# A change to a kernel

A Trainium2 kernel in raw Bass. Each change is traced through the code before it is run; then its result is given, and at the end why.

## The inputs

From the reference program:

~~~python
kernel_name = 'mk_seq_preln_d2_jaxref_r4_0e266a'
~~~

The reference program's inputs, by name, type and shape:

~~~text
L0_attn_x: float32 [1, 4096, 256]
L0_attn_Wk: float32 [64, 256]
L0_attn_Wv: float32 [64, 256]
L0_attn_Wq: float32 [64, 256]
L0_attn_fast_alpha: float32 []
L0_attn_slow_alpha: float32 []
L0_attn_nm_w1: float32 [128, 64]
L0_attn_nm_b1: float32 [128]
L0_attn_nm_w2: float32 [64, 128]
L0_attn_nm_b2: float32 [64]
L0_attn_ir_w1: float32 [64, 256]
L0_attn_ir_b1: float32 [64]
L0_attn_ir_w2: float32 [1, 64]
L0_attn_ir_b2: float32 [1]
L0_attn_pw: float32 [3, 256]
L0_attn_Wo: float32 [256, 64]
L0_attn_norm_w: float32 [64]
L0_ffn_w_router: float32 [256, 8]
L0_ffn_w1: float32 [8, 256, 1024]
L0_ffn_b1: float32 [8, 1024]
L0_ffn_w2: float32 [8, 1024, 256]
L0_ffn_b2: float32 [8, 256]
L1_attn_time_decay: float32 [256]
L1_attn_time_first: float32 [256]
L1_attn_W_tm: float32 [256, 768]
L1_attn_g1: float32 [256]
L1_attn_b1: float32 [256]
L1_attn_tmk: float32 [1, 1, 256]
L1_attn_tmv: float32 [1, 1, 256]
L1_attn_tmr: float32 [1, 1, 256]
L1_attn_W_cm: float32 [256, 1024]
L1_attn_W_cp: float32 [1024, 256]
L1_attn_g2: float32 [256]
L1_attn_b2: float32 [256]
L1_attn_cmk: float32 [1, 1, 256]
L1_attn_cmr: float32 [1, 1, 256]
L1_ffn_w1_w: float32 [1024, 256]
L1_ffn_w1_s: float32 [1024]
L1_ffn_w2_w: float32 [1024, 256]
L1_ffn_w2_s: float32 [1024]
L1_ffn_h1_w: float32 [1024, 1024]
L1_ffn_h1_s: float32 [1024]
L1_ffn_h2_w: float32 [1024, 1024]
L1_ffn_h2_s: float32 [1024]
L1_ffn_w3_w: float32 [256, 1024]
L1_ffn_w3_s: float32 [256]
~~~

## The kernel

This version passes the check below. Parts that the changes do not touch are left out, as marked.

~~~python
import concourse.bass as bass
from concourse import mybir
from contextlib import ExitStack
S, D, DS, HID, NE = 4096, 256, 64, 1024, 8
CH = 128
NC = S // CH
KT = D // 128
BT = 512
NB = S // BT
CPB = BT // CH
PJ = 3 * DS + 3
LOGIT = 0.8472978603872034
LEVELS = 7
TT = 256
# ... lines 15 to 19 left out
        self.eng, self.sem, self.done, self.here, self.at = eng, sem, 0, 0, None
# ... lines 21 to 37 left out
def build(nc, A):
    fp32, f32r, i32, u32 = mybir.dt.float32, mybir.dt.float32r, mybir.dt.int32, mybir.dt.uint32
    ALU, ACT, AX = mybir.AluOpType, mybir.ActivationFunctionType, mybir.AxisListType
    ds = bass.ds
    ctx = ExitStack()
    with ctx:
        def sem(name):
            return ctx.enter_context(nc.semaphore(name))
# ... lines 46 to 50 left out
        def bank(name):
            return ctx.enter_context(nc.psum_tensor(name, [128, 512], fp32))
# ... lines 53 to 62 left out
        def sb(name, shape, dt=fp32, to=None):
            return (to or ctx).enter_context(nc.sbuf_tensor(name, shape, dt))
        def f32(ap):
            return ap.bitcast(fp32)
        ident = sb("ident", [128, 128])
        one_m = sb("one_m", [128, 128])
        slotz = sb("slotz", [128, NC, 2], i32)
        sloty = sb("sloty", [128, NC, 2], i32)
        gate1 = sb("gate1", [128, NC])
        gate2 = sb("gate2", [128, NC])
        tiles0 = sb("tiles0", [1, NE + 1], i32)
        own0 = sb("own0", [1, NE], i32)
        small = sb("small", [128, 16, NC])
# ... lines 76 to 82 left out
        CK = WORDS // (128 * NC)
        lowb = sb("lowb", [128, CK], i32)
        px = ctx.enter_context(ExitStack())
# ... lines 86 to 91 stand in the diff
        wcat = sb("wcat", [128, KT, PJ], to=pa)
        wvT = sb("wvT", [128, KT, DS], to=pa)
        ir1T = sb("ir1T", [128, KT, DS], to=pa)
        ir2T = sb("ir2T", [DS, 1], to=pa)
# ... lines 96 to 107 stand in the diff
        zt = sb("zt", [128, 2, D], to=pa)
        zT = sb("zT", [128, KT, BT], to=pa)
        vT = sb("vT", [DS, BT], to=pa)
# ... lines 111 to 115 left out
        lam = sb("lam", [128, 2], to=pa)
        rev = sb("rev", [128, 2], to=pa)
        beta = sb("beta", [128, 2], to=pa)
# ... lines 119 to 154 stand in the diff
        XL = 4
        ld_x = [sem(f"x_loaded_{n}") for n in range(XL)]
        ld_w = sem("weights_and_scalars_loaded")
# ... lines 158 to 164 left out
        sq_rdy, sq_done = sem("sqrt_wanted"), sem("sqrt_done")
# ... lines 166 to 171 left out
        po_st, gc_ps, gc_rdy, ns_rdy, nst_ps, o_rdy, ot_ps, oT_rdy, wo_ps, x1_rdy = (
            sem("partial_output_steps"), sem("gate_columns_in_psum"), sem("gate_columns_taken"), sem("ns_ready"),
            sem("ns_back_in_psum"), sem("o_ready"), sem("oT_in_psum"), sem("oT_ready"), sem("attn_out_in_psum"),
# ... lines 175 to 177 left out
        rk_rdy, rk_ps, sl_rdy, scat = sem("mask_ready"), sem("ranks_in_psum"), sem("slots_ready"), sem("rows_scattered")
        ck_ld, ck_st = [sem1(f"check_loaded_{q}") for q in range(2)], sem1("check_taken")
        assert WORDS == NC * 128 * CK
        bulk = sem("weights_copied_and_zeros_stored")
# ... lines 182 to 187 stand in the diff
        for i in range(NB + 2):
            if i >= 2:
                n_ += 1
                VE_SQ[i - 2] = n_
            if 1 <= i < NB + 1:
                n_ += 1
                RO_SQ[i - 1] = n_
        half = [slice(m * DS, (m + 1) * DS) for m in range(2)]
# ... lines 196 to 200 left out
        def _(sp):
            for n in range(XL):
                cs = slice(n * NC // XL, (n + 1) * NC // XL)
                sp.dma_start(x_tok[:, cs, :], x_tok_d[:, cs, :]).then_inc(ld_x[n], 16)
# ... lines 205 to 213 stand in the diff
            sp.wait_ge(nu_out, 2 * NB + 2)
            sp.dma_start(raw_d, A["ffn"]).then_inc(bulk, 16)
            sp.wait_ge(consts, 2)
            for d_, a0, a1 in fills:
# ... lines 218 to 223 stand in the diff
            pool.wait_ge(sl_rdy, b + 1)
            for c in range(b * CPB, (b + 1) * CPB):
# ... lines 226 to 229 left out
        def _(pool):
            go = Steps(pool, p_st)
            go(nc.gpsimd.memset(ident[:, :], 0.0))
            nc.gpsimd.memset(one_m[:, :], 1.0)
            go(nc.gpsimd.memset(tri[:, :], 1.0))
            go(nc.gpsimd.affine_select(out=ident[:, :], in_=ident[:, :], compare_op=ALU.not_equal, fill=1.0,
# ... lines 236 to 268 left out
        def _(dve):
# ... lines 270 to 273 left out
            def ln_stats():
                for c in range(NC):
                    if c % (NC // XL) == 0:
                        dve.wait_ge(ld_x[c * XL // NC], 16)
                    last = V.bn_stats(st[:, c, :], x_tok[:, c, :])
# ... lines 279 to 282 left out
                V.tensor_scalar(small[:, T0, :], mv[:, :, 1], 1e-5, None, ALU.add).then_inc(sq_rdy, 1)
            dve.sem_inc(nu_out, 2)
# ... lines 285 to 291 stand in the diff
                go(V.tensor_scalar(beta[:, m:m + 1], al, -1.0, 1.0, ALU.mult, ALU.add))
                V.memset(pw_s[:, m, 0:1], 0.0)
                go(V.tensor_tensor_scan(pw_s[:, m, 1:129], al.broadcast_to([128, 128]), ident[:, :], 0.0,
# ... lines 295 to 300 left out
            for m in range(2):
                V.tensor_copy(maskL[:, m, 0, :], B[0][:, m * 128:(m + 1) * 128])
                V.tensor_copy(lamr[half[m], :], B[1][half[m], 128 * (m + 1):128 * (m + 2)]).then_inc(mk_cp, 1)
# ... lines 304 to 310 stand in the diff
            with dve.Fori(0, NB) as b:
                for j in range(CPB):
                    c = b * CPB + j
                    dve.wait_ge(zt_free, c + 1)
                    V.tensor_scalar(zt[:, j % 2, :], row(x_tok, c), row(mv, c)[:, 0:1],
                                    small[:, RSTD, ds(c, 1)], ALU.subtract, ALU.mult).then_inc(z_rdy, 1)
# ... lines 317 to 335 left out
            last.then_inc(sq_rdy, 1)
            dve.wait_ge(sq_done, 2)
# ... lines 338 to 355 left out
            def prepare(t, p, j):
# ... lines 357 to 360 left out
                V.tensor_scalar(KQ[:, p, j, 1, :], pr[:, pj(0)], u, None, ALU.mult).then_inc(kq_rdy, 1)
            def right_side(t, p, j):
# ... lines 363 to 369 left out
                V.tensor_scalar(X[:, p, j, 0, 1, :], pr[:, pj(DS)], beta[:, 1:2], u, ALU.mult, ALU.mult).then_inc(x_rdy, 1)
# ... lines 371 to 380 left out
            def apply(t, p, n):
                for j in range(2):
# ... lines 383 to 386 left out
                    V.tensor_tensor(x_, x_, B[2 + j][:, 0:256],
                                    ALU.subtract if n == 0 else ALU.add).then_inc(ap_rdy, 1)
            def rows_w(t, p, j):
                c = t * 2 + j
                dve.wait_ge(w_ps, c + 1)
                V.tensor_tensor(Wb[:, j, :].rearrange("p (m n) -> p m n", m=2), X[:, p, j, 0, :, :],
                                B[6][:, 0:128].rearrange("p (m n) -> p m n", m=2), ALU.subtract).then_inc(w_rdy, 1)
            def new_state(t, j):
# ... lines 395 to 403 left out
                V.tensor_scalar(k_, from_fast, by(T0), None, ALU.mult).then_inc(po_st, 1)
                V.scalar_tensor_tensor(v_, from_fast, -0.5, v_, ALU.mult, ALU.add).then_inc(po_st, 1)
                dve.wait_ge(po_st, c * 5 + 1)
                V.scalar_tensor_tensor(k_, from_slow, by(T2), k_, ALU.mult, ALU.add).then_inc(po_st, 1)
# ... lines 408 to 469 left out
            V.tensor_scalar(small[:, NG_, :], small[:, UN, :], 0.1, None, ALU.mult).then_inc(rk_rdy, 1)
            go(V.tensor_scalar(seen[:, 0, :], iota8[:, 0, :], float(S // 128), None, ALU.mult))
            def blk(b):
                return slice(b * CPB, (b + 1) * CPB)
            def neurons(b):
                q = b % 2
                dve.wait_ge(gc_rdy, b + 1)
                go(V.tensor_tensor(bN, gN[:, q, :], NU[:, b * BT:(b + 1) * BT], ALU.mult))
                first = 0.0 if b == 0 else nsT[:, 1 - q, BT - 1:BT]
                V.tensor_tensor_scan(nsT[:, q, :], aN[:, q, :], bN, first, ALU.mult, ALU.add).then_inc(ns_rdy, 1)
                dve.wait_ge(ns_rdy, b + 1)
            def outputs(b):
                q = b % 2
                dve.wait_ge(nst_ps, b + 1)
                for j in range(CPB):
                    c = b * CPB + j
                    last = V.scalar_tensor_tensor(ot[:, q, j, :], B[1][:, j * DS:(j + 1) * DS], small[:, P2, c:c + 1],
                                                  PR[:, c, pj(0)], ALU.mult, ALU.add)
                last.then_inc(o_rdy, 1)
                dve.wait_ge(o_rdy, b + 1)
                go(V.tensor_tensor(ts, ot[:, q, :, :], ot[:, q, :, :], ALU.mult))
                go(V.tensor_reduce(small[:, RO, blk(b)], ts, AX.X, ALU.add))
                V.tensor_scalar(small[:, RO, blk(b)], small[:, RO, blk(b)], 1.0 / DS, 1e-6, ALU.mult,
                                ALU.add).then_inc(sq_rdy, 1)
            def residual(b, wanted):
                dve.wait_ge(sq_done, wanted)
                go(V.reciprocal(small[:, RO, blk(b)], small[:, RO, blk(b)]))
# ... lines 497 to 503 stand in the diff
                for c in range(b * CPB, (b + 1) * CPB):
                    last = V.bn_stats(st[:, c, :], x_tok[:, c, :])
# ... lines 506 to 509 left out
                V.tensor_scalar(small[:, VE, blk(b)], mv[:, blk(b), 1], 1e-5, None, ALU.add).then_inc(sq_rdy, 1)
            def norm(b, wanted):
                dve.wait_ge(sq_done, wanted)
                go(V.reciprocal(small[:, RST1, blk(b)], small[:, VE, blk(b)]))
                V.scalar_tensor_tensor(small[:, NM, blk(b)], mv[:, blk(b), 0], -1.0, small[:, RST1, blk(b)],
                                       ALU.mult, ALU.mult).then_inc(z1_rdy, 1)
            bc = lambda a: a.rearrange("p (c o) -> p c o", o=1).broadcast_to([128, CPB, NE])
            three = lambda a: a.rearrange("p (c e) -> p c e", e=NE)
            def choose(b):
# ... lines 519 to 521 left out
                for n, (src, m_) in enumerate(((LGb, M1), (lg2[:, :, :], M2))):
                    go(V.tensor_reduce(small[:, m_, blk(b)], src, AX.X, ALU.max))
                    go(V.tensor_tensor(pick[:, :, :], src, bc(small[:, m_, blk(b)]), ALU.is_equal))
                    go(V.scalar_tensor_tensor(pick[:, :, :], pick[:, :, :], -64.0, iota8[:, :, :], ALU.mult, ALU.add))
                    go(V.tensor_reduce(small[:, UN, blk(b)], pick[:, :, :], AX.X, ALU.min))
                    go(V.tensor_tensor(OH[:, blk(b), n, :], pick[:, :, :], bc(small[:, UN, blk(b)]), ALU.is_equal))
                    if n == 0:
                        go(V.scalar_tensor_tensor(lg2[:, :, :], OH[:, blk(b), 0, :], -3e38, LGb, ALU.mult, ALU.add))
                V.tensor_tensor(mask[:, :, :], OH[:, blk(b), 0, :], OH[:, blk(b), 1, :], ALU.add).then_inc(rk_rdy, 1)
            def places(b):
                dve.wait_ge(rk_ps, b + 1)
                rank = B[7][:, 64:64 + CPB * NE].rearrange("p (c o e) -> p c o e", o=1, e=NE).broadcast_to([128, CPB, 2, NE])
                go(V.tensor_tensor(rkoh[:, :, :, :], OH[:, blk(b), :, :], rank, ALU.mult))
                go(V.tensor_reduce(SF[:, blk(b), :], rkoh[:, :, :, :], AX.X, ALU.add))
# ... lines 536 to 548 stand in the diff
                    norm(i - 2, VE_SQ[i - 2])
# ... lines 550 to 555 stand in the diff
            go(V.tensor_tensor(over[:, :, :], wide,
                               thr[:, :].rearrange("p (o t) -> p o t", o=1).broadcast_to([128, NE, S // TT]), ALU.is_gt))
            go(V.tensor_reduce(cnt8[:, 3, :], over[:, :, :], AX.X, ALU.add))
            go(V.tensor_scalar(cnt8[:, 3, :], cnt8[:, 3, :], float(MIN_TILES), None, ALU.max))
            go(V.tensor_tensor_scan(cnt8[:, 2, :], one_m[:, 0:NE], cnt8[:, 3, :], 0.0, ALU.mult, ALU.add))
# ... lines 561 to 588 stand in the diff
                    A_.activation(zT[:, k, :], B[k][:, :], ACT.Copy).then_inc(zT_rdy, 1)
                act.wait_ge(ti_ps, b + 1)
                A_.activation(gT[:, :], B[5][0:DS, :], ACT.Gelu, bias=b_ir1[:, :]).then_inc(gT_rdy, 1)
                act.wait_ge(hd_ps, b + 1)
                A_.activation(hT[:, :], B[6][:, :], ACT.Gelu, bias=b_nm1[:, :]).then_inc(hd_rdy, 1)
            act.wait_ge(sq_rdy, 2)
            A_.activation(small[:, RK, :], small[:, RK, :], ACT.Sqrt)
            A_.activation(small[:, RQ, :], small[:, RQ, :], ACT.Sqrt)
            A_.activation(small[:, P0:P0 + 3, :], small[:, P0:P0 + 3, :], ACT.Exp).then_inc(sq_done, 1)
            def transposed(t, p, j):
                act.wait_ge(kqt_ps, t * 2 + (j + 1))
                A_.activation(KQT[:, p, j, 0:3, :], B[4 + j][:, 0:384].rearrange("p (a n) -> p a n", a=3),
                              ACT.Copy).then_inc(kqt_rdy, 1)
            def square(t, p, n):
                for j in range(2):
                    act.wait_ge(sq_ps, t * (2 * LEVELS - 2) + (2 * n + j + 1))
                    src = B[j][:, :].rearrange("p (a n) -> p a n", a=4)
                    if n < LEVELS - 2:
                        A_.activation(L[:, p, j, (n + 1) % 2, :, :], src, ACT.Copy).then_inc(sq_cp, 1)
                    else:
                        A_.activation(L[:, p, j, (n + 1) % 2, 1::2, :], src[:, 1::2, :], ACT.Copy).then_inc(sq_cp, 1)
            def yt(t):
                act.wait_ge(yt_ps, t + 1)
                A_.activation(YT[:, :, :], B[7][:, 0:256].rearrange("p (j n) -> p j n", j=2),
                              ACT.Copy).then_inc(yt_rdy, 1)
# ... lines 614 to 631 left out
            def gates(b):
                q = b % 2
                act.wait_ge(gc_ps, b + 1)
                if b >= 2:
                    act.wait_ge(ns_rdy, b - 1)
                A_.activation(aN[:, q, :], B[0][0:DS, :], ACT.Copy, bias=1.0, scale=-1.0)
                A_.activation(gN[:, q, :], B[0][0:DS, :], ACT.Copy).then_inc(gc_rdy, 1)
            def root(s_, b, n):
                act.wait_ge(sq_rdy, n)
                A_.activation(small[:, s_, blk(b)], small[:, s_, blk(b)], ACT.Sqrt).then_inc(sq_done, 1)
            def out_columns(b):
# ... lines 643 to 649 stand in the diff
                    last = A_.activation(Z1[:, c, :], x_tok[:, c, :], ACT.Identity, bias=small[:, NM, c:c + 1],
                                         scale=small[:, RST1, c:c + 1])
                last.then_inc(z1_rdy, 1)
            def columns(b):
                act.wait_ge(z1_ps, b + 1)
                if b >= 1:
                    act.wait_ge(lg_ps, b)
# ... lines 657 to 675 stand in the diff
        @block.tensor
        def _(pe):
            T = nc.tensor
            I_ = ident[:, :]
            pe.sem_inc(zt_free, 2)
            pe.wait_ge(mk_rdy, 2)
            for m in range(2):
                T.transpose(B[0][:, m * 128:(m + 1) * 128], maskL[:, m, 1, :], I_)
                T.matmul(B[1][:, m:m + 1], pw_s[0:1, m, 1:129], one_m[0:1, 0:1], start=True, stop=True)
# ... lines 685 to 691 stand in the diff
                    for k in range(KT):
                        last = T.transpose(B[k][:, j * CH:(j + 1) * CH], zt[:, j % 2, k * 128:(k + 1) * 128], I_)
                    last.then_inc(zt_free, 1)
# ... lines 695 to 709 left out
                T.matmul(B[6][:, :], nm1T[:, :], vT[:, :], start=True, stop=True).then_inc(hd_ps, 1)
# ... lines 711 to 714 left out
                T.matmul(B[4][0:DS, :], nm2T[:, :], hT[:, :], start=True, stop=True).then_inc(nu_ps, 1)
# ... lines 716 to 807 left out
            def gate_columns(b):
                if b == 0:
                    pe.wait_ge(rk_rdy, 1)
                else:
                    pe.wait_ge(gc_rdy, b)
                for j in range(CPB):
                    c = b * CPB + j
                    last = T.matmul(B[0][0:DS, j * CH:(j + 1) * CH], small[:, NG_, c:c + 1].broadcast_to([128, DS]), I_,
                                    start=True, stop=True)
                last.then_inc(gc_ps, 1)
            def neuron_back(b):
                pe.wait_ge(ns_rdy, b + 1)
                if b >= 1:
                    pe.wait_ge(o_rdy, b)
                for j in range(CPB):
                    last = T.matmul(B[1][:, j * DS:(j + 1) * DS], nsT[:, b % 2, j * CH:(j + 1) * CH], ident[0:DS, 0:DS],
                                    start=True, stop=True)
                last.then_inc(nst_ps, 1)
            def output(b):
# ... lines 827 to 840 stand in the diff
                pe.wait_ge(z1_rdy, 2 * b + 2)
                if b >= 1:
                    pe.wait_ge(z1T_rdy, b)
                for j in range(CPB):
                    for k in range(KT):
                        last = T.transpose(B[5 + k][:, j * CH:(j + 1) * CH], Z1[:, b * CPB + j, k * 128:(k + 1) * 128], I_)
                last.then_inc(z1_ps, 1)
            def logits(b):
                pe.wait_ge(z1T_rdy, b + 1)
                if b >= 1:
                    pe.wait_ge(sl_rdy, b)
                for j in range(CPB):
                    for k in range(KT):
                        last = T.matmul(B[7][:, j * NE:(j + 1) * NE], zT[:, k, j * CH:(j + 1) * CH], wroT[:, k, :],
                                        start=(k == 0), stop=(k == KT - 1))
                last.then_inc(lg_ps, 1)
            def ranks(b):
                pe.wait_ge(rk_rdy, b + 2)
                out = lambda c: B[7][:, 64 + c * NE:64 + CPB * NE].rearrange("p (c e) -> p c e", e=NE)
                T.matmul(out(0), tri[:, :], mask[:, :, :], start=True, stop=False)
                T.matmul(out(0), one_m[:, :], seen[:, b % 2:b % 2 + 1, :].broadcast_to([128, CPB, NE]), start=False, stop=False)
                for c in range(CPB - 1):
                    last = T.matmul(out(c + 1), one_m[:, :], mask[:, c:c + 1, :].broadcast_to([128, CPB - 1 - c, NE]),
                                    start=False, stop=c == CPB - 2)
# ... lines 865 to 883 stand in the diff
        pa.close()
        pb = ctx.enter_context(ExitStack())
# ... lines 886 to 893 stand in the diff
        b2s = sb("b2s", [128, NE, D], to=pb)
        xg = sb("xg", [128, 2, D], to=pb)
        xT = [sb(f"xT{h}", [128, KT, TT], f32r, to=pb) for h in "hl"]
# ... lines 897 to 904 stand in the diff
                                                    sem("down_in_psum"), sem("y_ready"), sem("y_stored"))
        hs_free = sem("h_pair_read")
# ... lines 907 to 923 left out
        def _(sp):
            sp.dma_start(b1s[:, :], A["b1T"]).then_inc(eb_ld, 16)
            for e in range(NE):
                sp.dma_start(b2s[:, e, :], A["b2"][e:e + 1, :].broadcast_to([128, D])).then_inc(eb_ld, 16)
            def weights(e):
                sp.wait_ge(ew_free, e + 1)
                sp.dma_start(st1[:, :, :], w1_d[e]).then_inc(ew_ld, 16)
                sp.dma_start(st2[:, :, :], w2_d[e]).then_inc(ew_ld, 16)
            def rows(e, t0, i):
# ... lines 933 to 939 stand in the diff
                own = sp.value_load(own0[0:1, e:e + 1], min_val=MIN_TILES, max_val=S // TT)
                rows(e, t0, 0)
                if e + 1 < NE:
                    weights(e + 1)
# ... lines 944 to 947 left out
            sp.dma_start(xg[:, :, :], z1_d[0:TT, :].rearrange("(j p) d -> p j d", p=128)).then_inc(xg_ld, 16)
        @block.gpsimd
        def _(pool):
            go = Steps(pool, p_st2)
            scatter(pool, NB - 1)
            def split(e, q):
                pool.wait_ge(ew_ld, e * 32 + 32)
                pool.wait_ge(ex_done, e + 1)
# ... lines 956 to 959 left out
                nc.gpsimd.tensor_tensor(w2s[q][1][:, :, :], st2[:, :, :], f32(w2s[q][0][:, :, :]),
                                        ALU.subtract).then_inc(ew_rdy, 1)
                pool.wait_ge(ew_rdy, e + 1)
                pool.sem_inc(ew_free, 1)
# ... lines 964 to 966 left out
        def _(pe):
            T = nc.tensor
            pe.sem_inc(xt_ps, 1)
            pe.sem_inc(ex_done, 2)
# ... lines 971 to 977 left out
            def up(e, t):
                pe.wait_ge(ew_rdy, e + 1)
# ... lines 980 to 1000 left out
            def step(e, t, before, start):
                up(e, t)
                rows_T(t + 1)
                if not start:
                    down(before, t)
                    if before < e:
                        pe.drain().then_inc(ex_done, 1)
# ... lines 1008 to 1037 left out
        def _(dve):
# ... lines 1039 to 1042 left out
            dve.sem_inc(ew_free, 1)
            go = steps.on(dve)
            for e in range(1):
                dve.wait_ge(ew_ld, e * 32 + 32)
                for st_, w in ((st1, w1s[e]), (st2, w2s[e])):
                    go(V.tensor_copy(w[0][:, :, :], st_[:, :, :]))
                V.tensor_tensor(w1s[e][1][:, :, :], st1[:, :, :], f32(w1s[e][0][:, :, :]), ALU.subtract)
# ... lines 1050 to 1055 stand in the diff
                src = B[4][:, :].rearrange("p (k n) -> p k n", k=KT)
                V.tensor_copy(xT[0][:, :, :], src).then_inc(x_st, 1)
                dve.wait_ge(x_st, n + 1)
                V.tensor_tensor(xT[1][:, :, :], src, f32(xT[0][:, :, :]), ALU.subtract).then_inc(xT_rdy, 1)
            def y(e, n):
                dve.wait_ge(y_out, n * 16 + 16)
                for j in range(2):
                    dve.wait_ge(dn_ps, n * 2 + (j + 1))
                    V.tensor_tensor(yt[:, j, :], B[5 + j][:, 0:D], b2s[:, e, :], ALU.add).then_inc(y_rdy, 1)
            def step(e, t, before, start):
                rows_split(t + 1)
                for m in range(0, KH, 2):
# ... lines 1068 to 1077 left out
                    V.tensor_tensor(hs[1][:, m:m + 2, :], h32[:, m:m + 2, :], f32(hs[0][:, m:m + 2, :]),
                                    ALU.subtract).then_inc(h_rdy, 1)
# ... lines 1080 to 1086 left out
        KH = HID // 128
# ... lines 1088 to 1132 left out
        def _(sp):
            for n, v in enumerate(("time_decay", "time_first", "tmk", "tmv", "tmr", "g1", "b1v", "g2", "b2v", "cmk", "cmr")):
                sp.dma_start(vec[:, n, :], A[v]).then_inc(v_ld, 16)
            sp.dma_start(wst, byk(A["W_tm"])).then_inc(wt_ld, 16)
            sp.dma_start(tmr_, A["tm"].rearrange("(o n) -> o n", o=1).broadcast_to([128, 3 * D])).then_inc(wt_ld, 16)
# ... lines 1138 to 1143 left out
        def _(pool):
            P = nc.gpsimd
            def gather(c):
                for n, g in enumerate((g1, g2)):
                    pool.indirect_dma_start(g[:, c % NG, :], None, ym_d,
                                            bass.IndirectOffsetOnAxis(sloty[:, c, n:n + 1].bitcast(u32), 0)).then_inc(g_ld[c % NG], 16)
            for c in range(NG):
                gather(c)
            pool.dma_start(cst[:, :].rearrange("p (k n) -> p k n", k=KT), byk(A["W_cm"])).then_inc(cw_ld, 16)
# ... lines 1153 to 1155 left out
            for n, w in enumerate((wcm, wcp)):
# ... lines 1157 to 1160 left out
                P.tensor_tensor(flat[1], cst[:, :], f32(flat[0]), ALU.subtract).then_inc(cw_rdy, 1)
                pool.wait_ge(cw_rdy, n + 1)
                if n == 0:
                    pool.dma_start(cst[:, :].rearrange("p (k n) -> p k n", k=KH),
                                   A["W_cp"].rearrange("(k p) n -> p k n", p=128)).then_inc(cw_ld, 16)
        VE1, R1, VE2, R2, NM1, NM2 = 0, 1, 2, 3, 4, 5
        @block.vector
        def _(dve):
# ... lines 1169 to 1184 left out
            V.tensor_tensor(wtm[1][:, :, :], wst, f32(wtm[0][:, :, :]), ALU.subtract).then_inc(wts_rdy, 1)
# ... lines 1186 to 1190 left out
            def variances(b):
# ... lines 1192 to 1210 left out
                V.tensor_scalar(small[:, VE2, cs], small[:, VE2, cs], 1e-5, None, ALU.add).then_inc(sq_rdy, 1)
            def scales(b):
                cs = slice(b * CPB, (b + 1) * CPB)
                dve.wait_ge(sq_done, SQ + b + 1)
# ... lines 1215 to 1220 left out
            def low_part(b):
                dve.wait_ge(a3_hi, b + 1)
                V.tensor_tensor(a3s[1][:, :, :], a3[:, :, :], f32(a3s[0][:, :, :]), ALU.subtract).then_inc(a3_rdy, 1)
            def exponents(b):
# ... lines 1225 to 1231 left out
                V.tensor_tensor(E0, prev(MX), now(MX), ALU.subtract).then_inc(e_rdy, 1)
                V.tensor_tensor(E1, K_, now(MX), ALU.subtract).then_inc(e_rdy, 1)
# ... lines 1234 to 1295 left out
        def _(act):
# ... lines 1297 to 1302 left out
            def roots(b):
                act.wait_ge(sq_rdy, SQ + b + 1)
                cs = slice(b * CPB, (b + 1) * CPB)
                A_.activation(small[:, VE1, cs], small[:, VE1, cs], ACT.Sqrt)
                A_.activation(small[:, VE2, cs], small[:, VE2, cs], ACT.Sqrt).then_inc(sq_done, 1)
# ... lines 1308 to 1317 left out
            def inner(b):
# ... lines 1319 to 1326 left out
                A_.activation(a3s[0][:, :, :], a3[:, :, :], ACT.Copy).then_inc(a3_hi, 1)
            def columns(b):
                p = b % 2
                if b >= 2:
                    act.wait_ge(xa_rdy, b - 1)
                for k in range(KT):
                    if b == 0:
                        A_.activation(Z2[:, 0, k, 0:1], B[2 + k][:, 0:1], ACT.Copy)
                    A_.activation(Z2[:, p, k, 1:BT + 1], B[2 + k][:, :], ACT.Copy)
                if b >= 1:
                    last = A_.activation(Z2[:, p, :, 0:1], Z2[:, 1 - p, :, BT:BT + 1], ACT.Copy)
                else:
                    last = A_.activation(sc8[:, 4:5], sc8[:, 3:4], ACT.Copy)
                last.then_inc(zt_rdy, 1)
                act.wait_ge(xt_ps2, b + 1)
                for k in range(KT):
                    last = A_.activation(x2T[:, p, k, :], B[k][:, :], ACT.Copy)
                last.then_inc(xT_cp, 1)
# ... lines 1345 to 1350 left out
            def gates(b):
                act.wait_ge(km_ps, b * 3 + 3)
                for k in range(KT):
                    last = A_.activation(kvr[:, b % 2, 2, k, :], B[k][:, :], ACT.Sigmoid)
                last.then_inc(km_out, 1)
# ... lines 1356 to 1364 left out
            def weights(b):
                act.wait_ge(mn_rdy, b + 1)
                A_.activation(tmp[:, 4, :, :], tmp[:, 4, :, :], ACT.Exp, scale=-1.0)
                A_.activation(tmp[:, 3, :, :], tmp[:, 3, :, :], ACT.Exp).then_inc(mn_exp, 1)
# ... lines 1369 to 1402 left out
        def _(pe):
            T = nc.tensor
# ... lines 1405 to 1450 left out
        KH = HID // 128
# ... lines 1452 to 1475 left out
        def _(sp):
            xa, sx, x3 = byk(xa_d), byk(sx_d), byk(x3_d)
            def load(b, q, first=False):
                sp.dma_start(IN[:, q, 0, :, :], xa[:, :, ds(b * BT, BT)]).then_inc(cin_ld[q], 16)
                if first:
                    sp.dma_start(IN[:, q, 1, :, 1:BT], xa[:, :, 0:BT - 1]).then_inc(cin_ld[q], 16)
                    with nc.allow_non_contiguous_dma(reason="one column of 256 channels"):
                        sp.dma_start(IN[:, q, 1, :, 0:1], xa[:, :, S - 1:S]).then_inc(cin_ld[q], 16)
# ... lines 1484 to 1506 left out
        def _(dve):
# ... lines 1508 to 1513 left out
            def centre(b, q):
                dve.wait_ge(mean_ps, b + 1)
                V.tensor_tensor(IN[:, q, 0, :, :], IN[:, q, 0, :, :], one(B[0][:, :]), ALU.subtract).then_inc(xc_rdy, 1)
            def scale(b, q):
# ... lines 1518 to 1532 left out
                V.tensor_tensor(XNs[1][:, :, :], XN[:, :, :], f32(XNs[0][:, :, :]), ALU.subtract).then_inc(xn_rdy, 1)
            def low(b, m):
                i = m // 2
                dve.wait_ge(kk_hi, b * (KH // 2) + (i + 1))
                V.tensor_tensor(kh[1][:, m:m + 2, :], kq[:, i % 2, :, :], f32(kh[0][:, m:m + 2, :]),
                                ALU.subtract).then_inc(kk_rdy, 1)
# ... lines 1539 to 1586 left out
        def _(act):
# ... lines 1588 to 1591 left out
            def gate(b, q, first=False):
# ... lines 1593 to 1597 left out
                A_.activation(XNs[0][:, :, :], XN[:, :, :], ACT.Copy).then_inc(xn_hi, 1)
# ... lines 1599 to 1603 left out
            def turn(b, q, more=True):
                for m in range(0, KH, 2):
                    act.wait_ge(kq_sq, b * (KH // 2) + (m // 2 + 1))
                    A_.activation(kh[0][:, m:m + 2, :], kq[:, (m // 2) % 2, :, :], ACT.Copy).then_inc(kk_hi, 1)
# ... lines 1608 to 1678 left out
        fw_ld = {n: sem("ffn_loaded_" + n) for n in ("w1", "h1", "h2", "w3")}
# ... lines 1680 to 1692 left out
        def _(sp):
            sp.wait_ge(bulk, BULK)
            sp.dma_start(scl[:, :], A["scales"]).then_inc(sc_ld, 16)
# ... lines 1696 to 1700 left out
            def store(b):
                sp.wait_ge(o_rdy2, b + 1)
                sp.dma_start(byk(A["out"])[:, :, ds(b * BT, BT)], outb[:, :, :]).then_inc(o_out, 16)
# ... lines 1704 to 1712 left out
        def _(dve):
# ... lines 1714 to 1723 left out
            def split(dst, m):
                src = gq[:, m % 4:m % 4 + 2, :]
                go(V.tensor_copy(dst[0][:, m:m + 2, :], src))
                V.tensor_tensor(dst[1][:, m:m + 2, :], src, f32(dst[0][:, m:m + 2, :]), ALU.subtract).then_inc(h_spl, 1)
            def centre(b, q):
                dve.wait_ge(m2_ps, b + 1)
                V.tensor_tensor(xc[:, :, :], x3i[:, q, :, :], one(B[0][:, :]), ALU.subtract).then_inc(c2_rdy, 1)
            def scale(b):
# ... lines 1732 to 1735 left out
                V.tensor_tensor(fT[1][:, :, :], xc[:, :, :], f32(fT[0][:, :, :]), ALU.subtract).then_inc(f_rdy2, 1)
# ... lines 1737 to 1780 left out
        def _(act):
# ... lines 1782 to 1793 left out
            def gated(b):
                for m in range(KH):
                    act.wait_ge(bk_ps, b * (3 * KH) + (m + 1))
                    act.wait_ge(h_spl, b * HS + (2 + (m - 4) // 2 + 1))
                    A_.activation(gq[:, m % 4, :], B[2 + 2 * (m % 3)][:, :], ACT.Silu,
                                  scale=scl[:, off["w1"] + m:off["w1"] + m + 1]).then_inc(a_rdy, 1)
# ... lines 1800 to 1826 left out
        def _(pe):
            T = nc.tensor
# ... lines 1829 to 1844 left out
            def blocks(exact):
# ... lines 1846 to 1852 left out
                def gated(b):
                    pe.wait_ge(f_rdy2, b + 1)
                    pe.wait_ge(fw_ld["w1"], 32)
# ... lines 1856 to 1916 left out
def layout(I):
# ... lines 1918 to 1937 left out
    col = lambda n: g("L1_ffn_" + n).reshape(-1, 128).T
# ... lines 1939 to 1941 left out
def kernel(**inputs):
# ... lines 1943 to 1947 left out
    arrays, A = {}, {}
    for name, a in layout(inputs).items():
        arrays[f"in_{name}_dram"] = a
        A[name] = nc.dram_tensor(f"in_{name}_dram", a.shape, _mybir.dt.from_np(a.dtype), kind="ExternalInput").ap()
    A["out"] = nc.dram_tensor("out_0_dram", (D, S), _mybir.dt.float32, kind="ExternalOutput").ap()
# ... lines 1953 to 1955 left out
~~~

## The check

Each version is built for the chip and then run in the instruction-level simulator with its race detector on. The run must end, and the outputs must be finite and agree with the reference within bounds. A version can fail by a data race, a semaphore race, a deadlock, NaN or inf, wrong values, a read of memory that it has not written, or a refusal by the build. The simulator fills memory that was never written with NaN and refuses most reads of bytes that still belong to an earlier tile.

## Change 1, to the kernel above

~~~diff
--- before.py
+++ after.py
@@ -86,6 +86,13 @@
         x_tok = sb("x_tok", [128, NC, D], to=px)
         pz = ctx.enter_context(ExitStack())
         Z1 = sb("Z1", [128, NC, 256], to=pz)
+        st1 = sb("st1", [128, KT, HID], to=pz)
+        st2 = sb("st2", [128, HID // 128, D], to=pz)
+        OH = sb("OH", [128, NC, 2, NE], to=pz)
+        SF = sb("SF", [128, NC, 2], to=pz)
+        LG = sb("LG", [128, NC, NE], to=pz)
+        cnt8 = sb("cnt8", [128, 4, NE], to=pz)
+        iota8 = sb("iota8", [128, CPB, NE], to=pz)
         pa = ctx.enter_context(ExitStack())
         PR = sb("PR", [128, NC, 200], to=pa)
         NU = sb("NU", [DS, S], to=pa)
@@ -96,12 +103,12 @@
         nm1T = sb("nm1T", [DS, 2 * DS], to=pa)
         nm2T = sb("nm2T", [2 * DS, DS], to=pa)
         wroT = sb("wroT", [128, KT, NE], to=pa)
-        woT = sb("woT", [DS, D], to=pa)
-        woN = sb("woN", [DS, D], to=pa)
+        woT = sb("woT", [2 * DS, D], to=pa)
+        woN = sb("woN", [2 * DS, D], to=pa)
         b_ir1 = sb("b_ir1", [DS, 1], to=pa)
         b_nm1 = sb("b_nm1", [2 * DS, 1], to=pa)
         b_nm2 = sb("b_nm2", [DS, 1], to=pa)
-        normw = sb("normw", [DS, 1], to=pa)
+        normw = sb("normw", [2 * DS, 1], to=pa)
         scal = sb("scal", [128, 4], to=pa)
         st = sb("st", [128, NC, 6], to=pa)
         mv = sb("mv", [128, NC, 2], to=pa)
@@ -119,36 +126,33 @@
         blam = sb("blam", [128, 2], to=pa)
         alC = sb("alC", [128, 2], to=pa)
         state = sb("state", [128, 2, DS], to=pa)
-        KQ = sb("KQ", [128, 2, 2, 4, DS], to=pa)
+        st2f = st2[:, :, :].rearrange("p k d -> p (k d)")
+        KQT = st1[:, :, :].rearrange("p k n -> p (k n)").rearrange("p (a b c n) -> p a b c n", a=2, b=2, c=4)
+        KQ = st2f[:, 0:1024].rearrange("p (a b c n) -> p a b c n", a=2, b=2, c=4)
+        X = st2f[:, 1024:2048].rearrange("p (a b c d n) -> p a b c d n", a=2, b=2, c=2, d=2)
         KR = sb("KR", [128, 2, 2, 2, DS], to=pa)
-        KQT = sb("KQT", [128, 2, 2, 4, 128], to=pa)
-        X = sb("X", [128, 2, 2, 2, 2, DS], to=pa)
         L = sb("L", [128, 2, 2, 2, 4, 128], to=pa)
         QM = sb("QM", [128, 2, 2, 2, 128], to=pa)
         YT = sb("YT", [128, 2, 128], to=pa)
         lamr = sb("lamr", [128, 128], to=pa)
         Wb = sb("Wb", [128, 2, 128], to=pa)
         Lv = L[:, :, :, :, :, :].rearrange("p a b c d e -> p (a b c d e)")
+        oT2 = Lv[:, 7 * BT:7 * BT + 256].rearrange("p (q n) -> p q n", q=2)
         aN, gN, nsT = (Lv[0:DS, n * 2 * BT:(n + 1) * 2 * BT].rearrange("p (q n) -> p q n", q=2) for n in range(3))
-        bN, oT = (Lv[0:DS, 6 * BT + n * BT:7 * BT + n * BT] for n in range(2))
-        LG = sb("LG", [128, NC, NE], to=pa)
+        bN = Lv[0:DS, 6 * BT:7 * BT]
         big = sb("big", [128, NC, DS], to=pa)
         ot = big[:, 0:2 * CPB, :].rearrange("p (q c) d -> p q c d", q=2)
         ts = big[:, 2 * CPB:3 * CPB, :]
-        OH = sb("OH", [128, NC, 2, NE], to=pa)
-        SF = sb("SF", [128, NC, 2], to=pa)
         lg2 = sb("lg2", [128, CPB, NE], to=pa)
         pick = sb("pick", [128, CPB, NE], to=pa)
         mask = sb("mask", [128, CPB, NE], to=pa)
         rkoh = sb("rkoh", [128, CPB, 2, NE], to=pa)
         seen = sb("seen", [128, 2, NE], to=pa)
         iota_i = sb("iota_i", [128, CPB, NE], i32, to=pa)
-        iota8 = sb("iota8", [128, CPB, NE], to=pa)
         thr_i = sb("thr_i", [128, S // TT], i32, to=pa)
         thr = sb("thr", [128, S // TT], to=pa)
         over = sb("over", [128, NE, S // TT], to=pa)
         tri = sb("tri", [128, 128], to=pa)
-        cnt8 = sb("cnt8", [128, 4, NE], to=pa)
         ckb = sb("ckb", [128, 2, CK], i32, to=pa)
         zero = sb("zero", [128, 4 * D], to=pa)
         B = [bank(f"bank{i}") for i in range(8)]
@@ -182,6 +186,7 @@
         YF = 2 + MT_FULL
         fills = ((z1_d, 0, NE * S // 512), (ym_d, YF * TT // 512, (MT + 2) * TT // 512))
         BULK = 16 * (1 + sum(a1 - a0 for _, a0, a1 in fills))
+        ew_ld = sem("expert_weights_loaded")
         x_rdy, lq_rdy, mk_cp = sem1("right_side_ready"), sem1("decayed_q_ready"), sem1("decay_rows_ready")
         zt_free, mk_rdy, mk_ps = sem1("z_buffer_free"), sem1("masks_ready"), sem1("mask_transposes_in_psum")
         RO_SQ, VE_SQ, n_ = {}, {}, 2
@@ -205,9 +210,9 @@
             col = lambda a: a.rearrange("(p o) -> p o", o=1)
             for dst, src in ((wcat, A["wcatT"]), (wvT, A["wvT"]), (ir1T, A["ir1T"]), (wroT, A["wroT"])):
                 sp.dma_start(dst[:, :, :], src.rearrange("(k p) n -> p k n", p=128)).then_inc(ld_w, 16)
-            for dst, src in ((ir2T, A["ir2T"]), (nm1T, A["nm1T"]), (nm2T, A["nm2T"]), (woT, A["woT"]),
+            for dst, src in ((ir2T, A["ir2T"]), (nm1T, A["nm1T"]), (nm2T, A["nm2T"]), (woT[0:DS, :], A["woT"]), (woT[DS:2 * DS, :], A["woT"]),
                              (b_ir1, col(A["ir_b1"])), (b_nm1, col(A["nm_b1"])), (b_nm2, col(A["nm_b2"])),
-                             (normw, col(A["norm_w"]))):
+                             (normw[0:DS, :], col(A["norm_w"])), (normw[DS:2 * DS, :], col(A["norm_w"]))):
                 sp.dma_start(dst[:, :], src).then_inc(ld_w, 16)
             for n, a in enumerate((A["fast_alpha"], A["slow_alpha"], A["ir_b2"])):
                 sp.dma_start(scal[:, n:n + 1], a.rearrange("(o n) -> o n", o=1).broadcast_to([128, 1])).then_inc(ld_w, 16)
@@ -218,6 +223,9 @@
                 v = d_.rearrange("(a p r) d -> a p (r d)", p=128, r=4)
                 for a in range(a0, a1):
                     sp.dma_start(v[a], zero[:, :]).then_inc(bulk, 16)
+            sp.wait_ge(rk_rdy, 1)
+            sp.dma_start(st1[:, :, :], A["w1"].rearrange("e (k p) n -> e p k n", p=128)[0]).then_inc(ew_ld, 16)
+            sp.dma_start(st2[:, :, :], A["w2"].rearrange("e (k p) n -> e p k n", p=128)[0]).then_inc(ew_ld, 16)
         RSTD, RK, RQ, US, P0, P1, P2, UN, QKD, RO, IMP, T0, T1, T2, T3, RST1 = range(16)
         NG_, VE, NM, M1, M2 = IMP, RK, RQ, P0, P1
         def scatter(pool, b):
@@ -285,7 +293,7 @@
             dve.sem_inc(pj_out, 2)
             V.memset(lowb[:, :], 0).then_inc(ck_st, 2)
             ln_stats()
-            dve.wait_ge(ld_w, 16 * 15)
+            dve.wait_ge(ld_w, 16 * 17)
             dve.wait_ge(consts, 2)
             for m in range(2):
                 al = scal[:, m:m + 1]
@@ -304,7 +312,7 @@
                 go(V.tensor_copy(lam[:, m:m + 1], B[1][:, m:m + 1]))
                 V.tensor_scalar(alC[:, m:m + 1], B[1][:, 2 + m:3 + m], scal[:, m:m + 1], None, ALU.mult)
                 go(V.tensor_tensor(blam[:, m:m + 1], beta[:, m:m + 1], lam[:, m:m + 1], ALU.mult))
-            dve.wait_ge(ld_w, 16 * 15)
+            dve.wait_ge(ld_w, 16 * 17)
             go(V.tensor_scalar(woN[:, :], woT[:, :], normw[:, :], None, ALU.mult))
             dve.wait_ge(sq_done, 1)
             go(V.reciprocal(small[:, RSTD, :], small[:, T0, :]))
@@ -497,7 +505,7 @@
                 dve.wait_ge(wo_ps, b + 1)
                 for j in range(CPB):
                     c = b * CPB + j
-                    last = V.scalar_tensor_tensor(x_tok[:, c, :], B[3 + j // 2][:, (j % 2) * D:(j % 2 + 1) * D],
+                    last = V.scalar_tensor_tensor(x_tok[:, c, :], B[3 + j % 2][:, (j // 2) * D:(j // 2 + 1) * D],
                                                   small[:, RO, c:c + 1], x_tok[:, c, :], ALU.mult, ALU.add)
                 last.then_inc(x1_rdy, 1)
                 dve.wait_ge(x1_rdy, b + 1)
@@ -536,13 +544,19 @@
                 V.tensor_copy(slotz[:, blk(b), :], SF[:, blk(b), :]).then_inc(sl_rdy, 1)
                 go(V.tensor_reduce(cnt8[:, 0, :], mask[:, :, :].rearrange("p c e -> p e c"), AX.X, ALU.add))
                 go(V.tensor_tensor(seen[:, (b + 1) % 2, :], seen[:, b % 2, :], cnt8[:, 0, :], ALU.add))
+            def exponents_of_gates():
+                every = small[:, M1, :].rearrange("p (c o) -> p c o", o=1).broadcast_to([128, NC, NE])
+                V.tensor_tensor(small[:, M2, :], small[:, M2, :], small[:, M1, :], ALU.subtract)
+                V.tensor_tensor(LG[:, :, :], LG[:, :, :], every, ALU.subtract).then_inc(sq_rdy, 1)
             for i in range(NB + 4):
-                if i >= 4:
-                    places(i - 4)
                 if i < NB:
                     neurons(i)
                 if 2 <= i < NB + 2:
                     residual(i - 2, RO_SQ[i - 2])
+                if i == NB + 3:
+                    exponents_of_gates()
+                if i >= 4:
+                    places(i - 4)
                 if 1 <= i < NB + 1:
                     outputs(i - 1)
                 if 2 <= i < NB + 2:
@@ -550,6 +564,10 @@
                 if 3 <= i < NB + 3:
                     choose(i - 3)
             dve.sem_inc(rk_rdy, 1)
+            dve.wait_ge(sq_done, 3 + 2 * NB)
+            go(V.tensor_reduce(small[:, T2, :], LG[:, :, :], AX.X, ALU.add))
+            go(V.reciprocal(gate1[:, :], small[:, T2, :]))
+            V.tensor_tensor(gate2[:, :], gate1[:, :], small[:, M2, :], ALU.mult)
             dve.wait_ge(rk_ps, NB + 1)
             go(V.scalar_tensor_tensor(cnt8[:, 0, :], iota8[:, 0, :], -float(S), B[7][:, 0:NE], ALU.mult, ALU.add))
             wide = cnt8[:, 0, :].rearrange("p (e o) -> p e o", o=1).broadcast_to([128, NE, S // TT])
@@ -561,28 +579,12 @@
             V.memset(tiles0[:, 0:1], 0)
             V.tensor_copy(own0[:, :], cnt8[0:1, 3, :])
             V.tensor_copy(tiles0[0:1, 1:NE + 1], cnt8[0:1, 2, :])
-            go(V.tensor_tensor(cnt8[:, 1, :], cnt8[:, 2, :], cnt8[:, 3, :], ALU.subtract))
-            go(V.tensor_scalar(cnt8[:, 1, :], cnt8[:, 1, :], 2.0, float(TT), ALU.add, ALU.mult))
-            go(V.scalar_tensor_tensor(cnt8[:, 1, :], iota8[:, 0, :], -float(S), cnt8[:, 1, :], ALU.mult, ALU.add))
-            oh = OH[:, :, :, :].rearrange("p c n e -> p (c n) e")
-            go(V.tensor_tensor(oh, oh, cnt8[:, 1, :].rearrange("p (o e) -> p o e", o=1).broadcast_to([128, 2 * NC, NE]), ALU.mult))
-            go(V.tensor_reduce(small[:, T0:T0 + 2, :].rearrange("p a c -> p (a c)"), oh, AX.X, ALU.add))
-            sf = SF[:, :, :].rearrange("p c n -> p (c n)")
-            go(V.tensor_tensor(sf, sf, small[:, T0:T0 + 2, :].rearrange("p a c -> p (a c)"), ALU.add))
-            go(V.tensor_copy(sloty[:, :, :].rearrange("p c n -> p (c n)"), sf))
-            all_ = lambda a: a.rearrange("p (c o) -> p c o", o=1).broadcast_to([128, NC, NE])
-            go(V.tensor_tensor(small[:, M2, :], small[:, M2, :], small[:, M1, :], ALU.subtract))
-            V.tensor_tensor(LG[:, :, :], LG[:, :, :], all_(small[:, M1, :]), ALU.subtract).then_inc(sq_rdy, 1)
-            dve.wait_ge(sq_done, 3 + 2 * NB)
-            go(V.tensor_reduce(small[:, T2, :], LG[:, :, :], AX.X, ALU.add))
-            go(V.reciprocal(gate1[:, :], small[:, T2, :]))
-            go(V.tensor_tensor(gate2[:, :], gate1[:, :], small[:, M2, :], ALU.mult))
         @block.scalar
         def _(act):
             A_ = nc.scalar
             act.wait_ge(sq_rdy, 1)
             A_.activation(small[:, T0, :], small[:, T0, :], ACT.Sqrt).then_inc(sq_done, 1)
-            act.wait_ge(ld_w, 16 * 15)
+            act.wait_ge(ld_w, 16 * 17)
             with act.Fori(0, NB) as b:
                 act.wait_ge(zt_free, b * CPB + (CPB + 2))
                 for k in range(KT):
@@ -643,7 +645,7 @@
                 act.wait_ge(ot_ps, b + 1)
                 if b >= 1:
                     act.wait_ge(wo_ps, b)
-                A_.activation(oT, B[2][0:DS, :], ACT.Copy).then_inc(oT_rdy, 1)
+                A_.activation(oT2, B[2][:, 0:256].rearrange("p (q n) -> p q n", q=2), ACT.Copy).then_inc(oT_rdy, 1)
             def rows(b):
                 act.wait_ge(z1_rdy, 2 * b + 1)
                 for c in range(b * CPB, (b + 1) * CPB):
@@ -657,19 +659,19 @@
                 for k in range(KT):
                     last = A_.activation(zT[:, k, :], B[5 + k][:, :], ACT.Copy)
                 last.then_inc(z1T_rdy, 1)
+            gates(0)
             for i in range(NB + 3):
-                if i == 0:
-                    gates(0)
+                if i >= 3:
+                    columns(i - 3)
                 if i + 1 < NB:
                     gates(i + 1)
                 if 2 <= i < NB + 2:
                     root(VE, i - 2, VE_SQ[i - 2])
                 if 1 <= i < NB + 1:
+                    root(RO, i - 1, RO_SQ[i - 1])
                     out_columns(i - 1)
-                    root(RO, i - 1, RO_SQ[i - 1])
                 if 2 <= i < NB + 2:
                     rows(i - 2)
-                    columns(i - 2)
             act.wait_ge(sq_rdy, 3 + 2 * NB)
             A_.activation(small[:, M2, :], small[:, M2, :], ACT.Exp)
             A_.activation(LG[:, :, :], LG[:, :, :], ACT.Exp).then_inc(sq_done, 1)
@@ -685,7 +687,7 @@
                 T.matmul(B[1][:, 128 * (m + 1):128 * (m + 2)], one_m[0:1, :], pw_s[0:1, m, 1:129], start=True, stop=True)
                 last = T.matmul(B[1][:, 2 + m:3 + m], one_m[0:1, :], pw_s[0:1, m, 128:129], start=True, stop=True)
             last.then_inc(mk_ps, 1)
-            pe.wait_ge(ld_w, 16 * 15)
+            pe.wait_ge(ld_w, 16 * 17)
             with pe.Fori(0, NB) as b:
                 for j in range(CPB):
                     pe.wait_ge(z_rdy, b * CPB + (j + 1))
@@ -827,14 +829,17 @@
                 pe.wait_ge(o_rdy, b + 1)
                 if b >= 1:
                     pe.wait_ge(oT_rdy, b)
-                for j in range(CPB):
-                    last = T.matmul(B[2][0:DS, j * CH:(j + 1) * CH], ot[:, b % 2, j, :], I_, start=True, stop=True)
+                for j in range(0, CPB, 2):
+                    last = T.transpose(B[2][:, j * DS:j * DS + 128], ot[:, b % 2, j:j + 2, :].rearrange("p c d -> p (c d)"), I_)
                 last.then_inc(ot_ps, 1)
+                if b + 1 < NB:
+                    neuron_back(b + 1)
                 pe.wait_ge(oT_rdy, b + 1)
                 if b >= 1:
                     pe.wait_ge(x1_rdy, b)
                 for j in range(CPB):
-                    last = T.matmul(B[3 + j // 2][:, (j % 2) * D:(j % 2 + 1) * D], oT[:, j * CH:(j + 1) * CH], woN[:, :],
+                    h = half[j % 2]
+                    last = T.matmul(B[3 + j % 2][:, (j // 2) * D:(j // 2 + 1) * D], oT2[h, j // 2, :], woN[h, :],
                                     start=True, stop=True)
                 last.then_inc(wo_ps, 1)
             def z1_columns(b):
@@ -865,19 +870,19 @@
                 last.then_inc(rk_ps, 1)
             gate_columns(0)
             gate_columns(1)
-            for i in range(NB + 3):
-                if i >= 3:
+            for i in range(NB + 4):
+                if i >= 4:
+                    ranks(i - 4)
+                if 3 <= i < NB + 3:
+                    z1_columns(i - 3)
+                if i == 0:
+                    neuron_back(0)
+                if i + 2 < NB:
+                    gate_columns(i + 2)
+                if 3 <= i < NB + 3:
                     logits(i - 3)
-                if i < NB:
-                    neuron_back(i)
                 if 1 <= i < NB + 1:
                     output(i - 1)
-                if i + 2 < NB:
-                    gate_columns(i + 2)
-                if 2 <= i < NB + 2:
-                    z1_columns(i - 2)
-                if i >= 3:
-                    ranks(i - 3)
             pe.wait_ge(rk_rdy, NB + 2)
             T.matmul(B[7][:, 0:NE], one_m[:, :], seen[:, NB % 2, :], start=True, stop=True).then_inc(rk_ps, 1)
         pblk.close()
@@ -886,8 +891,6 @@
         KH = HID // 128
         w1_d = A["w1"].rearrange("e (k p) n -> e p k n", p=128)
         w2_d = A["w2"].rearrange("e (k p) n -> e p k n", p=128)
-        st1 = sb("st1", [128, KT, HID], to=pb)
-        st2 = sb("st2", [128, KH, D], to=pb)
         w1s = [[sb(f"w1_{q}{h}", [128, KT, HID], f32r, to=pb) for h in "hl"] for q in range(2)]
         w2s = [[sb(f"w2_{q}{h}", [128, KH, D], f32r, to=pb) for h in "hl"] for q in range(2)]
         b1s = sb("b1s", [128, NE * KH], to=pb)
@@ -897,8 +900,7 @@
         h32 = sb("h32", [128, KH, TT], to=pb)
         hs = [sb(f"hs{h}", [128, KH, TT], f32r, to=pb) for h in "hl"]
         yt = sb("yt", [128, 2, D], to=pb)
-        ew_ld, ew_free, ew_rdy, ex_done = (sem("expert_weights_loaded"), sem("expert_stage_free"),
-                                           sem("expert_weights_split"), sem("expert_done"))
+        ew_free, ew_rdy, ex_done = (sem("expert_stage_free"), sem("expert_weights_split"), sem("expert_done"))
         eb_ld, xg_ld, xt_ps, xT_rdy = (sem("expert_biases_loaded"), sem("rows_loaded"), sem("rows_T_in_psum"),
                                        sem("rows_T_split"))
         up_ps, h_act, h_rdy, dn_ps, y_rdy, y_out = (sem("up_in_psum"), sem("gelu_done"), sem("h_split"),
@@ -933,7 +935,6 @@
                 sp.wait_ge(xt_ps, t0 + i + 1)
                 sp.dma_start(xg[:, :, :], z1_d[ds(i * TT + e * S, TT), :].rearrange("(j p) d -> p j d", p=128))\
                   .then_inc(xg_ld, 16)
-            weights(0)
             sp.wait_ge(scat, 16 * 2 * NC)
             for e in range(NE):
                 t0 = sp.value_load(tiles0[0:1, e:e + 1], min_val=MIN_TILES * e, max_val=MT - MIN_TILES * (NE - e))
@@ -1050,6 +1051,15 @@
                 V.tensor_tensor(w2s[e][1][:, :, :], st2[:, :, :], f32(w2s[e][0][:, :, :]), ALU.subtract).then_inc(ew_rdy, 1)
                 dve.wait_ge(ew_rdy, e + 1)
                 dve.sem_inc(ew_free, 1)
+            go(V.tensor_tensor(cnt8[:, 1, :], cnt8[:, 2, :], cnt8[:, 3, :], ALU.subtract))
+            go(V.tensor_scalar(cnt8[:, 1, :], cnt8[:, 1, :], 2.0, float(TT), ALU.add, ALU.mult))
+            go(V.scalar_tensor_tensor(cnt8[:, 1, :], iota8[:, 0, :], -float(S), cnt8[:, 1, :], ALU.mult, ALU.add))
+            oh = OH[:, :, :, :].rearrange("p c n e -> p (c n) e")
+            go(V.tensor_tensor(oh, oh, cnt8[:, 1, :].rearrange("p (o e) -> p o e", o=1).broadcast_to([128, 2 * NC, NE]), ALU.mult))
+            go(V.tensor_reduce(small[:, T0:T0 + 2, :].rearrange("p a c -> p (a c)"), oh, AX.X, ALU.add))
+            sf = SF[:, :, :].rearrange("p c n -> p (c n)")
+            go(V.tensor_tensor(sf, sf, small[:, T0:T0 + 2, :].rearrange("p a c -> p (a c)"), ALU.add))
+            go(V.tensor_copy(sloty[:, :, :].rearrange("p c n -> p (c n)"), sf))
             dve.wait_ge(eb_ld, 16 * (NE + 1))
             def rows_split(n):
                 dve.wait_ge(xt_ps, n + 2)
~~~

### Trace

1. Hunks in order.
- Pools: `st1`, `st2`, `OH`, `SF`, `LG`, `cnt8`, `iota8` move to `pz`, which is opened before `pa`. `woT`, `woN`, `normw` grow to 128 partitions.
- `KQT` becomes a view of `st1`. `KQ` and `X` become views of `st2`. `oT2` replaces `oT` inside `Lv`.
- SP: two more loads on `ld_w` (15 to 17). `ew_ld` is declared early, and expert 0 weights load after `rk_rdy >= 1`.
- DVE: residual bank mapping, `exponents_of_gates`, loop order, gate reductions moved, `sloty` work moved to the next block.
- ACT: `out_columns` reads `B[2]` on 128 partitions; `columns` delayed by one trip; `root(RO)` before `out_columns`.
- PE: paired transposes, `neuron_back(b+1)` inside `output`, new loop order.
- Block two: `weights(0)` and the local `ew_ld` removed; the `sloty` work added.

2. Shapes. `st1` is KT*HID = 2048 words per partition; `KQT` is 2*2*4*128 = 2048. `st2` is 8*256 = 2048; `KQ` is 2*2*4*64 = 1024, and `X` is 2*2*2*2*64 = 1024. All fit. `oT2` occupies Lv words 3584 to 3840 of 4096 (L is 2*2*2*4*128 = 4096). `bN` is 3072 to 3584, and aN/gN/nsT take 0 to 3072. They are disjoint.

3. Space. In phase A, `st1`+`st2` (16 KiB) replace the same bytes of KQ, KQT and X (4+8+4 KiB). OH (2 KiB), SF, LG and the small ones only move. `woT`, `woN` keep their per-partition bytes, since the free size is unchanged. So phase A is level. In phase B, st1/st2 move from `pb` to `pz`, also level, plus OH 2048, SF 256, LG 1024, cnt8 128, iota8 128 bytes, about 3.5 KiB. The total cannot be formed from the printed lines. `pb` follows `pa.close()`, and `pz` stays open, since the last scatter still reads Z1.

4. The count of `ld_w`. wcat, wvT, ir1T, wroT: 4. The second list had 8 (ir2T, nm1T, nm2T, woT, three biases, normw) and now has 10. The scalars are 3. That makes 17, and every printed wait is 16*17. `woN` over 128 partitions reads `woT` and `normw`, both halves loaded. Good.

5. Are the early weight loads ordered after all users of KQT, KQ and X? SP waits `rk_rdy >= 1`. The first increment is `V.tensor_scalar(small[:, NG_, :], ... ).then_inc(rk_rdy, 1)`, on DVE after the time loop. KQT readers include PE matmuls; the last of them feed PSUM results that DVE consumed before `NG_`, provided the left-out lines 408 to 469 wait for them. `KQT[:, p, j, 0:3, :]` is written by ACT in `transposed`, ahead of those matmuls. X is read by DVE and PE, with results again taken by DVE, directly or by way of ACT's `yt`. Same-engine completion on DVE: earlier DVE reads of X and writes of KQ precede NG_, but the race detector may want them complete; completion of a later instruction on an in-order engine comes after earlier ones. The Trainium skill's PSUM page calls the VectorE queue strict FIFO. `NG_` is derived from `small[:, UN, :]`, which follows reductions that `go` awaits. The final state is also computed from X; a last-chunk PE read of KQT whose result is dropped would be a hole, but that lies in unseen lines.

6. Does anything prefetch into KQ past the end, such as `prepare(t + 1)`? Those lines are left out. DVE program order would put it before `NG_`; a PE transpose of a surplus chunk could lag. Not shown.

7. SP order. SP is in order, and the `rk_rdy` wait comes after the zero fills. The fills feed `bulk`, not a prerequisite of `rk_rdy`. No later SP work in block one is shown, so no cycle. In block two `weights(e + 1)` waits `ew_free >= e + 2`. Previously `weights(0)` waited `ew_free >= 1`, supplied by `dve.sem_inc(ew_free, 1)`. Then e=1 needs 2: DVE's sem_inc plus the one after its split. Still met. `ew_ld >= 32` for e=0 is given by the two loads. Good. `bulk` waits are unaffected.

8. PSUM in `output`. `T.transpose(B[2][:, j*64:j*64+128], ot[:, q, j:j+2, :])`: in is [128 tokens, 128], out [128, 128], columns 0:128 and 128:256. Partitions 0:64 hold channels of chunk j, 64:128 of chunk j+1. `oT2[h, j // 2, :]` with h = half[j % 2] is right. `ot` at `j:j+2` is contiguous, so the rearrange is legal.

9. Row tiles. The matmul for odd j has lhsT at partition 64 and K=64, a different row tile from even j. The Trainium skill's PSUM page warns that two row tiles may not write one bank × quadrant at once. Even j writes `B[3]`, odd j `B[4]`: j=0 B3 col 0, j=1 B4 col 0, j=2 B3 col 256, j=3 B4 col 256. The change in bank map closes this, and the residual reads `B[3 + j % 2][:, (j // 2) * D...]` identically. Each `start=True` is a single matmul, so bit clearing loses nothing.

10. PE loop, first trips. i=0: neuron_back(0) waits ns_rdy>=1, gate_columns(2) waits gc_rdy>=2. ACT: gates(0), then i=0 gates(1) (b<2, no ns wait). DVE i=0 neurons(0). gc_rdy=2 comes. i=1: gate_columns(3) waits gc_rdy 3; ACT i=1 gates(2) needs gc_ps 3 and ns_rdy 1: met. PE output(0) waits o_rdy 1; DVE i=1 neurons(1) needs gc_rdy 2, then outputs(0) needs nst_ps 1: met. Then neuron_back(1) waits ns_rdy 2, o_rdy 1: met. oT_rdy 1: ACT i=1 root(RO,0) then out_columns(0), needs sq_rdy RO_SQ[0] from outputs(0): met.

11. Trip 2. DVE: neurons(2), residual(0) needs sq_done RO_SQ[0]=3 and wo_ps 1; outputs(1) needs nst_ps 2, done in trip 1; norm(0) needs sq_done VE_SQ[0]. The numbering has VE_SQ[i-2] before RO_SQ[i-1] at i=2: VE_SQ[0]=4, RO_SQ[1]=5. DVE emits VE inside residual, then RO in outputs. ACT does root(VE,0), then root(RO,1). They agree. PE trip 2: gate_columns(4), output(1), whose out matmuls wait x1_rdy 1, from residual(0): met. `rows(0)` needs z1_rdy 1 from norm(0): met.

12. Trip 3. PE: z1_columns(0) waits z1_rdy 2 (norm plus rows): met. It precedes gate_columns(5), which waits gc_rdy 5; ACT trip 3 begins with columns(0), waiting z1_ps 1, then gates(4). Then PE logits(0) waits z1T_rdy 1: met. DVE trip 3: choose(0) needs lg_ps 1, emitted before output(2): met. neurons(3) needs gc_rdy 4, from ACT trip 2. PE trip 3 output(2) needs o_rdy 3, before choose(0) on DVE. No cycle.

13. Trip 4. PE ranks(0) waits rk_rdy 2, from choose(0). z1_columns(1) waits z1_rdy 4 and z1T_rdy 1. DVE places(0) waits rk_ps 1, after neurons(4) (gc_rdy 5, ACT trip 3) and residual(2). logits(1) waits sl_rdy 1 from places(0): met. ranks(1) in trip 5 reads `mask` and `seen[1]`, and waits rk_rdy 3 from choose(1), which follows places(0)'s `go` on seen. ACT columns(1) waits lg_ps 1 before rewriting zT. `mask` is rewritten by choose(1) after rk_ps 1 was seen. Good. B[7] is written by ranks(0) at cols 64:96 while DVE reads LG columns; rk_rdy comes after choose's reads.

14. Could PE logits(1) clear bits of ranks? ranks(0) finished its group in order first. B[0] and `gate_columns`: unchanged guard gc_rdy. B[1] in neuron_back(b+1) waits o_rdy b+1, which follows DVE's reads. nsT slot (b+1)%2: neurons(b+1) overwrites slot of b-1; PE read of b-1 is seen through nst_ps b in outputs(b-1). With DVE trip b+1: neurons(b+1) comes after outputs(b-1) of trip b. Met.

15. The tail, NB=8, trips 0 to 11. sq_rdy: before the loop 2, then 16, giving 18; `exponents_of_gates` gives 19 = 3 + 2*NB. ACT waits 19, sq_done then 19. It runs at i=11, after choose(7) at i=10. M1, M2 alias P0, P1; P1 is not P2 (outputs reads P2). LG writes are complete? LGb comes from lines 519 to 521, awaited through go. Two consecutive DVE ops: the first writes `small[:, M2, :]`, the second reads M1 and LG; no dependence. The increment on the second reaches ACT, which reads M2; FIFO completion covers it. places(7) uses OH, SF, UN not at issue: it reads no LG. ACT's trips end at i=10 with columns(7). Good.

16. places(7) and the last count. PE trip 11: ranks(7) waits rk_rdy 9 = NG_ + 8 choose. Then PE waits rk_rdy 10 = `dve.sem_inc(rk_rdy, 1)`. places ends with `go` on seen. Good. `dve.wait_ge(sq_done, 19)` follows, with ACT free of other waits. `gate2` ends without `go` before rk_ps; its reader is a later block.

17. Moved `sloty` work: it uses cnt8 rows 2 and 3, iota8, OH, SF, `small`, all in `pz` or `ctx`, alive. cnt8[2] was awaited by go. `T0, T1, RST1` names exist in the same build function. `scatter(pool, NB - 1)` reads slotz, not sloty. Its readers, `gather(c)`, sit in a later block, past `pblk`-style block end. The DVE writes T0:T0+2 of `small`; expert code shows no other use of it. DVE reaches it before rows_split, so PE and SP merely wait longer. The same engine's `T2` was used earlier; no conflict.

18. Are Z1's close and st1's use consistent? st1 is used until expert 7; the point where `pz` closes is left out, as is whether the SBUF stack order holds there. Previously `pz` closed after `pa`; `pb` is opened on top of it, and Z1 was in use by scatter in that block, so it must have outlived the block at least.

19. Weighing. Riskiest access is the early load into the KQT/KQ/X bytes, ordered by `sp.wait_ge(rk_rdy, 1)` behind DVE's consumption of the time loop; the row-tile hazard is closed by `B[3 + j % 2]`. No printed line fails; residual doubt sits in the left-out time loop and the space total. The forecast is a pass.

Verdict before the run: it passes the check (chance of passing: 77 in 100).

### Result

The version passed the check. It also gave the right result on a Trainium2 chip.

## Why change 1 passed

A near version failed with a data race:

~~~text
PsumBankConflict: PSUM bank conflict (core 0): DVE READ(bank1) and the earlier PE WRITE(bank1) both use PSUM bank 1, partitions 0-31, and nothing orders them: the earlier instruction is PE instruction #1772 and engine DVE is only synchronized with PE instructions through #1764.
Prior Instruction I-3363 :  PE Matmult out=[dt.float32@bank1_set+448:[[512, 128], [1, 64]]] in=[dt.float32@ident_set:[[128, 64], [1, 64]], dt.float32@L_set+2944:[[4096, 64], [1, 128]]] start_tensor_calc=True stop_tensor_calc=True tile_size=(64, 128) tile_position=(0, 0)  update:S[ns_back_in_psum]++1
[cut]
~~~

From that version to this one:

~~~diff
--- before.py
+++ after.py
@@ -492,5 +492,5 @@
                 for j in range(CPB):
                     c = b * CPB + j
-                    last = V.scalar_tensor_tensor(ot[:, q, j, :], B[1][:, (4 * q + j) * DS:(4 * q + j + 1) * DS], small[:, P2, c:c + 1],
+                    last = V.scalar_tensor_tensor(ot[:, q, j, :], B[1][:, j * DS:(j + 1) * DS], small[:, P2, c:c + 1],
                                                   PR[:, c, pj(0)], ALU.mult, ALU.add)
                 last.then_inc(o_rdy, 1)
@@ -819,11 +819,10 @@
                 last.then_inc(gc_ps, 1)
             def neuron_back(b):
-                q = b % 2
                 pe.wait_ge(ns_rdy, b + 1)
-                if b >= 2:
-                    pe.wait_ge(o_rdy, b - 1)
+                if b >= 1:
+                    pe.wait_ge(o_rdy, b)
                 for j in range(CPB):
-                    last = T.matmul(B[1][:, (4 * q + j) * DS:(4 * q + j + 1) * DS], nsT[:, q, j * CH:(j + 1) * CH],
-                                    ident[0:DS, 0:DS], start=True, stop=True)
+                    last = T.matmul(B[1][:, j * DS:(j + 1) * DS], nsT[:, b % 2, j * CH:(j + 1) * CH], ident[0:DS, 0:DS],
+                                    start=True, stop=True)
                 last.then_inc(nst_ps, 1)
             def output(b):
@@ -834,4 +833,6 @@
                     last = T.transpose(B[2][:, j * DS:j * DS + 128], ot[:, b % 2, j:j + 2, :].rearrange("p c d -> p (c d)"), I_)
                 last.then_inc(ot_ps, 1)
+                if b + 1 < NB:
+                    neuron_back(b + 1)
                 pe.wait_ge(oT_rdy, b + 1)
                 if b >= 1:
@@ -853,5 +854,5 @@
                 pe.wait_ge(z1T_rdy, b + 1)
                 if b >= 1:
-                    pe.wait_ge(rk_rdy, b + 1)
+                    pe.wait_ge(sl_rdy, b)
                 for j in range(CPB):
                     for k in range(KT):
@@ -875,6 +876,6 @@
                 if 3 <= i < NB + 3:
                     z1_columns(i - 3)
-                if i < NB:
-                    neuron_back(i)
+                if i == 0:
+                    neuron_back(0)
                 if i + 2 < NB:
                     gate_columns(i + 2)
~~~

The place most easily broken is PSUM bank 1. `neuron_back(b)` writes it from TensorE, and `outputs(b-1)` reads it on VectorE through `B[1][:, j * DS:(j + 1) * DS]`. This version moves the call into `output(b)`, as `neuron_back(b + 1)`. What keeps it right is `if b >= 1: pe.wait_ge(o_rdy, b)`: `last.then_inc(o_rdy, 1)` follows the four reads, so no write of the next block starts before the last block has been read.

The near version split the bank into two column halves with `(4 * q + j) * DS` and waited only for `o_rdy` at `b - 1`. `neuron_back(i)` then ran while `outputs(i - 1)` could still be reading the other half. The message's PE write at `bank1+448` is (4·1+3)·64, the last matmul of an odd block. The DVE side is cut; likely it is `outputs` of the even block before it.

The deciding rule is in the message and in the Trainium skill's PSUM page: two engines must be ordered by bank and quadrant, and disjoint columns do not help. By that page the overlap raises an error on the chip; no chip run of the near version is shown.

With every block in the same columns of bank 1, calling `neuron_back(i)` ahead of `output(i - 1)` would hold the PE until `outputs(i - 1)` had read. Placing it after the transposes costs no extra wait, since `output(b)` has already waited for `o_rdy` at `b + 1`.

The trace in hindsight. Step 14 decided it: `neuron_back(b+1) waits o_rdy b+1, which follows DVE's reads`, the wait whose weaker form raced in the near version. Step 9 closed the row-tile hazard with `B[3 + j % 2]`, and steps 10 to 13 found no cycle.

Steps 5 and 6 rested on the left-out time loop, step 3 on an unformed space total, and step 18 on the unseen close of `pz`. The pass settles these in the simulator: the build found space, and no race was reported on the early `st1` and `st2` loads. The chip run gave the right result.

To carry over. When a PSUM tile is double-buffered or its producer is issued earlier, check that the two halves lie in different banks or quadrants, or that the producer waits for the readers of the bank and quadrants it writes; disjoint columns of one bank and quadrant are not enough.
